# A change to a kernel

A Trainium2 kernel in raw Bass. Each change is traced through the code before it is run; then its result is given, and at the end why.

## The inputs

The reference program's inputs, by name, type and shape:

~~~text
x: float32 [1, 2048, 256]
ctx_1024: float32 [1, 1601, 256]
mask_1x1xSxS2_ik0: int32 [1, 1, 2048, 1601]
L0_attn_Wq: float32 [256, 256]
L0_attn_Wk: float32 [256, 256]
L0_attn_Wv: float32 [256, 256]
L0_attn_q_gamma: float32 [16]
L0_attn_q_beta: float32 [16]
L0_attn_k_gamma: float32 [16]
L0_attn_k_beta: float32 [16]
L0_attn_Wo: float32 [256, 256]
L0_attn_bo: float32 [256]
L0_xattn_Wq: float32 [256, 256]
L0_xattn_bq: float32 [256]
L0_xattn_Wk: float32 [256, 256]
L0_xattn_bk: float32 [256]
L0_xattn_Wv: float32 [256, 256]
L0_xattn_bv: float32 [256]
L0_xattn_Wo: float32 [256, 256]
L0_xattn_bo: float32 [256]
L0_ffn_weight: float32 [256, 256]
L0_ffn_bias: float32 [256]
L1_attn_w_attn: float32 [768, 256]
L1_attn_b_attn: float32 [768]
L1_attn_w_proj: float32 [256, 256]
L1_attn_b_proj: float32 [256]
L1_attn_w_fc: float32 [1024, 256]
L1_attn_b_fc: float32 [1024]
L1_attn_w_mlp_proj: float32 [256, 1024]
L1_attn_b_mlp_proj: float32 [256]
L1_xattn_q_w: float32 [256, 256]
L1_xattn_q_b: float32 [256]
L1_xattn_k_w: float32 [256, 256]
L1_xattn_k_b: float32 [256]
L1_xattn_v_w: float32 [256, 256]
L1_xattn_v_b: float32 [256]
L1_xattn_o_w: float32 [256, 256]
L1_xattn_o_b: float32 [256]
L1_ffn_gate_w: float32 [8, 256]
L1_ffn_gate_bias: float32 [8]
L1_ffn_w1: float32 [8, 512, 256]
L1_ffn_w2: float32 [8, 256, 512]
L1_ffn_w3: float32 [8, 512, 256]
L1_ffn_sw1: float32 [512, 256]
L1_ffn_sw2: float32 [256, 512]
L1_ffn_sw3: float32 [512, 256]
~~~

## The kernel

This version passes the check below. Parts that the changes do not touch are left out, as marked.

~~~python
from contextlib import ExitStack, contextmanager
import numpy as np
import concourse.bass as bass
from concourse import mybir
F32 = mybir.dt.float32
BF16 = mybir.dt.bfloat16
F32R = mybir.dt.float32r
I32 = mybir.dt.int32
I16 = mybir.dt.int16
FP8 = mybir.dt.float8e4
ALU = mybir.AluOpType
ACT = mybir.ActivationFunctionType
AX = mybir.AxisListType.X
RMAX = bass.bass_isa.ReduceOp.max
P = 128
S = 2048
S2 = 1601
D = 256
H = 16
HD = D // H
NT = S // P
NT2 = -(-S2 // P)
NC = D // P
CH = 512
HALF = S // 2
# ... lines 26 to 29 left out
NE = 9
INTER = 512
# ... lines 32 to 38 stand in the diff
@contextmanager
def phase(nc):
    number = nc.next_id()
    turns = PHASES_SO_FAR[id(nc)] = PHASES_SO_FAR.get(id(nc), 0) + 1
    first = FIRST_SEMAPHORE + PHASE_SEMAPHORES * (turns % 2)
    sems = []
    def sem(name):
        assert len(sems) < PHASE_SEMAPHORES
        sems.append(nc.alloc_semaphore(name=f"{name}_{number}", num=first + len(sems)))
        return sems[-1]
    yield sem
    nc.clear_and_free_semaphores(sems)
# ... lines 51 to 53 left out
    def __init__(self, eng, sem, start=0):
        self.eng, self.sem, self.n = eng, sem, start
# ... lines 56 to 59 left out
def load_phase(nc, e):
    with phase(nc) as sem:
        loaded = sem("loaded")
        with nc.Block() as block:
            @block.sync
            def _(sp):
                pairs = [(e.ident, e.d["ident"])]
                pairs += [(e.wide[:, i * P:(i + 1) * P], e.d[n]) for i, n in enumerate(("masked", "upper", "lower"))]
                pairs += [(e.xT, e.d["xT"].rearrange("(k p) t -> p k t", p=P))]
                for dst, src in pairs:
                    sp.dma_start(dst, src).then_inc(loaded, 16)
                sp.wait_ge(loaded, 16 * len(pairs))
            @block.vector
            def _(dve):
                nc.vector.memset(e.ones_row, 1.0)
                nc.vector.memset(e.eps5, 1e-5)
                nc.vector.memset(e.eps10, 1e-10)
                dve.wait_ge(loaded, 16 * 5)
# ... lines 78 to 114 stand in the diff
    for kt, (a, n) in enumerate(k_tiles):
        for half in range(2):
            first = max(0, a - half * HALF) if causal else 0
            if first < HALF:
                slots.append((kt, n, half, first, causal and a // HALF == half, half == 1))
    ns = len(slots)
# ... lines 121 to 124 left out
    nu = len(units)
    pieces_max = max(u[1] for u in units) + 1
    M_BANKS, S_FIRST, O_BANK, P_SLOTS = 3, 3, 7, 4
# ... lines 128 to 135 left out
    turn = max(n for n in range(ns) if sum(width[n + 1:ns - 2]) >= lead)
# ... lines 137 to 141 left out
    before = {n: share[ring[i - 1]] if i else 0 for i, n in enumerate(ring)}
    early_units = share[ns - 1]
    with ExitStack() as held, phase(nc) as sem:
        number = nc.next_id()
        slots_memory = held.enter_context(nc.sbuf_tensor(f"parts_{number}", [P, SLOTS * 5 * CH // 2], F32))[:, :]
        rest = slots_memory[:, 0:SLOTS * CH].rearrange("p (i n) -> p i n", i=SLOTS)
        parts = slots_memory[:, SLOTS * CH:].bitcast(BF16).rearrange("p (i s n) -> p i s n", i=SLOTS, s=3)
        stacks = [held.enter_context(nc.sbuf_tensor(f"stack{i}_{number}", [P, 2 * S], BF16))[:, :] for i in range(3)]
# ... lines 150 to 152 left out
        unit_ready, unit_used, parts_set = sem("unit_ready"), sem("unit_used"), sem("parts_set")
        s_ready, exp_done, pv_done = sem("s_ready"), sem("exp_done"), sem("pv_done")
        front_made, v_kept, v_shifted, o_copied = sem("front_made"), sem("v_kept"), sem("v_shifted"), sem("o_copied")
        loaded, high, rest_made, middle, low = (sem(n) for n in ("loaded", "high", "rest_made", "middle", "low"))
# ... lines 157 to 165 stand in the diff
            return e.ps[:, first:first + 2, :].rearrange("p a b -> p (a b)")
        def front_bank(item):
            return e.ps[:, S_FIRST + place[item] % FRONT, :]
        def store(eng, i):
            job, dst, o, a, n = work[i]
            eng.wait_ge(high, i + 1)
            eng.wait_ge(middle, i + 1)
            eng.wait_ge(low, i + 1)
            eng.dma_start(dst[8 * o:8 * o + 8, :, :, a:a + n].rearrange("h d s t -> (h d) s t"),
                          parts[:, i % SLOTS, :, 0:n]).then_inc(stored[i % SLOTS], 16)
# ... lines 176 to 178 left out
        def quarter(j, rows=32):
            return slice(32 * j, 32 * j + rows)
        with nc.Block() as block:
            @block.sync
            def _(sp):
# ... lines 184 to 195 left out
                def place_max(h):
                    b = h % 3
                    sp.wait_ge(max_chain, MAX_STEPS * (h + 1))
# ... lines 199 to 203 left out
                    sp.wait_ge(max_out, 32 * (h + 1))
# ... lines 205 to 214 stand in the diff
                    sp.dma_start(dst, src).then_inc(ahead_in, 16)
                for i in range(0, len(work), 2):
                    store(sp, i)
                    if i == n_first + 2:
                        stored_until(sp, n_first)
# ... lines 220 to 225 stand in the diff
                        load(h + 2)
                    if h:
                        keep_out(h - 1)
                    if h + 1 < H:
                        place_max(h + 1)
# ... lines 231 to 241 stand in the diff
                    store(pool, i)
                pool.wait_ge(ahead_in, 16 * len(ahead))
                if v_bias:
                    if loads:
                        pool.wait_ge(loaded, 16 * len(loads))
                    shift = e.bv_row.rearrange("p (h d) -> p h d", h=H)
                    for t, (a, n) in enumerate(k_tiles):
# ... lines 249 to 258 stand in the diff
                    staged = 0
# ... lines 260 to 273 left out
                if select:
                    for h in range(H):
                        for n, (kt, rows, half, first, diagonal, last) in enumerate(slots):
                            if diagonal:
                                pool.wait_ge(exp_done, h * ns + n + 1)
# ... lines 279 to 290 stand in the diff
                    act.wait_ge(front_made, place["cut", i] + 1)
                    if i >= SLOTS:
                        act.wait_ge(stored[i % SLOTS], 16 * (i // SLOTS))
                    nc.scalar.activation(parts[:, i % SLOTS, 0, 0:n], front_bank(("cut", i))[:, 0:n], ACT.Identity,
                                         bias=0.0 if bias is None else bias[:, o:o + 1]).then_inc(high, 1)
                def cut_middle(i):
                    n = work[i][-1]
                    act.wait_ge(rest_made, i + 1)
                    nc.scalar.activation(parts[:, i % SLOTS, 1, 0:n], rest[:, i % SLOTS, 0:n], ACT.Copy).then_inc(middle, 1)
# ... lines 300 to 313 left out
                for h in range(H):
                    for n, (kt, rows, half, first, diagonal, last) in enumerate(slots):
                        g = h * ns + n
                        tile = h * nk + kt
                        act.wait_ge(s_ready, g + 1)
                        if tile >= P_SLOTS:
                            act.wait_ge(pv_done, tile - P_SLOTS + 1)
                        nc.scalar.activation(e.prob[tile % P_SLOTS][0:rows, half * HALF + first:(half + 1) * HALF],
                                             S_PS(g)[0:rows, first:HALF], ACT.Exp, scale=Q_SCALE).then_inc(exp_done, 1)
# ... lines 323 to 328 stand in the diff
                    f = place[kind, i]
# ... lines 330 to 332 left out
                    bank = front_bank((kind, i))
# ... lines 334 to 392 left out
                def product(h, n):
# ... lines 394 to 398 left out
                    if kt == 0 and h:
                        pe.wait_ge(o_copied, h)
                    weights = e.prob[tile % P_SLOTS].rearrange("p (b j q) -> p b j q", j=4, q=P)
                    for j in range(4):
# ... lines 403 to 405 left out
                        end = kt == (12 + j if causal else nk - 1)
# ... lines 407 to 412 stand in the diff
                    made(kind, i)
                for u in range(nu):
# ... lines 415 to 417 left out
                pe.wait_ge(v_kept, nk)
                if v_bias:
                    pe.wait_ge(v_shifted, nk)
# ... lines 421 to 425 left out
                for h in range(H):
                    for n in range(ns):
# ... lines 428 to 433 left out
                        middle = -(-len(now) // 2)
                        for u in now[:middle]:
                            unit(turned, u)
                        if slots[n][5]:
# ... lines 438 to 443 stand in the diff
                    (w, bias, src), dst, o, a, n = work[i]
                    bank = front_bank(("cut", i))[:, 0:n]
                    dve.wait_ge(high, i + 1)
                    if i >= SLOTS:
                        dve.wait_ge(low, i - SLOTS + 1)
# ... lines 449 to 474 left out
                def finish_max(h, step):
# ... lines 476 to 483 left out
                    elif step == 2:
                        made = nc.vector.scalar_tensor_tensor(out=e.mrest, in0=e.mfin, scalar=-1.0, in1=high,
# ... lines 486 to 488 left out
                    elif step == 4:
                        made = nc.vector.tensor_tensor(low, e.mrest, middle, ALU.subtract)
                    elif step == 5:
                        if h:
# ... lines 493 to 498 stand in the diff
                if loads:
                    dve.wait_ge(loaded, 16 * len(loads))
# ... lines 501 to 505 left out
                for b in range(3):
                    nc.vector.memset(ks[b][KQ:KM, 0:keys], 1.0).then_inc(stack_set, 1)
                for m in e.mpart:
                    nc.vector.memset(m, -3.0e38).then_inc(parts_set, 1)
                nc.vector.memset(e.values[:, :, :, HD], 1.0).then_inc(parts_set, 1)
# ... lines 511 to 515 left out
                for h in range(1, H):
                    for u in range(nu):
# ... lines 518 to 525 stand in the diff
    groups = NT // G
    with phase(nc) as sem:
        loaded, made, centred, squared, spread, rooted, inverse, scaled = (sem(n) for n in (
            "loaded", "made", "centred", "squared", "spread", "rooted", "inverse", "scaled"))
        x_in = sem("x_in")
        chain_sem, pool_sem, spread_tables = sem("chain"), sem("pool_chain"), sem("spread_tables")
# ... lines 532 to 543 left out
            def _(sp):
                for dst, src in loads[:2]:
                    sp.dma_start(dst, src.rearrange("(k p) o -> p k o", p=P)).then_inc(loaded, 16)
                for dst, src in loads[2:]:
                    sp.dma_start(dst, src).then_inc(loaded, 16)
                for dst, name in small:
                    sp.dma_start(dst, e.d[name].partition_broadcast(P)).then_inc(loaded, 16)
                sp.dma_start(e.x_nat, e.d["x"].rearrange("(t p) c -> p t c", p=P)).then_inc(x_in, 16)
                sp.wait_ge(x_in, 16)
            @block.tensor
            def _(pe):
                pe.wait_ge(loaded, 16 * n_loads)
                for g in range(groups):
                    if g >= 2:
                        pe.wait_ge(centred, g - 1)
                    for i in range(G):
                        t = g * G + i
                        for c in range(NC):
                            last = nc.tensor.matmul(e.ps[:, (g % 2) * G + i, :], e.xT[:, c, t * P:(t + 1) * P],
                                                    e.w_a[:, c, :], start=(c == 0), stop=(c == NC - 1))
                    last.then_inc(made, 1)
            @block.scalar
            def _(act):
                for g in range(groups):
                    act.wait_ge(centred, g + 1)
                    if g >= 2:
                        act.wait_ge(spread, g - 1)
                    nc.scalar.activation(e.r_sq[g % 2], e.r_xc[g % 2], ACT.Square).then_inc(squared, 1)
                    act.wait_ge(spread, g + 1)
                    nc.scalar.activation(e.r_std[g % 2], e.r_var[g % 2], ACT.Sqrt, bias=e.eps5, scale=1.0 / HD).then_inc(rooted, 1)
            @block.gpsimd
            def _(pool):
                chain = Chain(pool, pool_sem)
                for g in range(groups):
                    pool.wait_ge(inverse, g + 1)
                    xc = e.r_xc[g % 2]
                    chain.link(nc.gpsimd.tensor_tensor(rows(xc), rows(xc), e.r_inv[g % 2].unsqueeze(2).broadcast_to([P, N, HD]), ALU.mult))
                    four = xc.rearrange("p (t c) -> p t c", t=G)
                    if g == 0:
                        pool.wait_ge(spread_tables, 1)
                    chain.link(nc.gpsimd.tensor_tensor(four, four, e.gamma.unsqueeze(1).broadcast_to([P, G, 2 * D]), ALU.mult))
                    nc.gpsimd.tensor_tensor(four, four, e.beta.unsqueeze(1).broadcast_to([P, G, 2 * D]), ALU.add).then_inc(scaled, 1)
# ... lines 586 to 626 left out
def output_phase(nc, e, loads, products, addend, bias_row, total, normed, eps, scale=None, turn=True, prefetch=()):
    with phase(nc) as sem:
        loaded, made, used, biased = sem("loaded"), sem("made"), sem("used"), sem("biased")
        measured, rooted, chain_sem = sem("measured"), sem("rooted"), sem("chain")
        normed_sem, turned, fetched = sem("normed"), sem("turned"), sem("fetched")
        groups = [(c, g) for g in range(NT // 4) for c in range(NC)] if turn else []
        with nc.Block() as block:
# ... lines 634 to 638 left out
            def _(sp):
                for d, s in loads:
                    sp.dma_start(d, s).then_inc(loaded, 16)
                for d, s in prefetch:
                    sp.dma_start(d, s).then_inc(fetched, 16)
                if prefetch:
                    sp.wait_ge(fetched, 16 * len(prefetch))
            @block.gpsimd
            def _(pool):
                if bias_row is not None and scale is None:
                    for t in range(NT):
                        nc.gpsimd.tensor_tensor(total[:, t, :], addend[:, t, :], bias_row, ALU.add).then_inc(biased, 1)
# ... lines 651 to 699 left out
            def _(act):
                act.wait_ge(measured, 1)
                nc.scalar.activation(e.std, e.mv[:, :, 1], ACT.Sqrt, bias=eps).then_inc(rooted, 1)
                for b in range(0, len(groups), 2):
                    act.wait_ge(turned, b + 1)
# ... lines 705 to 720 stand in the diff
                nc.gpsimd.partition_all_reduce(e.amax_all, e.amax, P, RMAX).then_inc(reduced, 1)
            @block.vector
            def _(dve):
# ... lines 724 to 730 stand in the diff
                chain.link(nc.vector.tensor_scalar(e.amax_all, e.amax_all, 1e-12, None, ALU.max))
                chain.link(nc.vector.reciprocal(e.qscale, e.amax_all))
                chain.link(nc.vector.tensor_scalar(e.qscale, e.qscale, 448.0, 448.0, ALU.mult, ALU.min))
                chain.link(nc.vector.reciprocal(e.descale, e.qscale))
                chain.link(nc.vector.tensor_tensor(e.descale2, e.descale[:, 0:1], e.descale[:, 1:2], ALU.mult))
                for pair in range(0, len(jobs), 2):
# ... lines 737 to 752 left out
                    both(lambda src, dst, which, v, m: nc.vector.tensor_tensor(v, v, m, ALU.add))
                    both(lambda src, dst, which, v, m: nc.vector.tensor_tensor(dst, v, m, ALU.subtract))
# ... lines 755 to 773 stand in the diff
                        if g >= 4:
                            pe.wait_ge(act_done, g - 3)
# ... lines 776 to 778 left out
                        last.then_inc(up_ready, 1)
                def down(i):
                    pe.wait_ge(act_done, (i + 1) * nf)
                    for t in range(4):
# ... lines 783 to 789 left out
                        last.then_inc(down_ready, 1)
# ... lines 791 to 793 left out
                        down(i - 1)
# ... lines 795 to 801 stand in the diff
                    for f in range(nf):
                        act.wait_ge(up_ready, i * nf + f + 1)
                        nc.scalar.activation(e.hT[i % 2][:, f, :], e.ps[:, (i * nf + f) % 4, :], ACT.Gelu_apprx_tanh,
                                             bias=e.b_fc[:, f:f + 1]).then_inc(act_done, 1)
            @block.vector
# ... lines 807 to 816 stand in the diff
    nch = S // CH
    FIRST_SHARED = 2
    LATE = E // 2
    with phase(nc) as sem, nc.sbuf_tensor(f"w2_{nc.next_id()}", [P, E * ni * D], F32) as w2_memory, \
            nc.sbuf_tensor(f"shared_h_{nc.next_id()}", [P, ni * CH], F32) as h_memory:
# ... lines 822 to 824 left out
        logits_made, centred, exped, chain_sem, chosen = (sem(n) for n in ("logits_made", "centred", "exped", "chain", "chosen"))
        ranked, tiles_known, x_kept_out = sem("ranked"), sem("tiles_known"), sem("x_kept_out")
        rows_set, columns_set, summed, listed = sem("rows_set"), sem("columns_set"), sem("summed"), sem("listed")
# ... lines 828 to 835 left out
        measured, rooted, shifted, normed_sem, stored = (sem(n) for n in ("measured", "rooted", "shifted", "normed", "stored"))
# ... lines 837 to 846 left out
        def out_bank(i):
            return e.ps[:, 6 + i % 2, 0:D]
# ... lines 849 to 1140 left out
                def keep_out(i):
                    dve.wait_ge(out_ready, i + 1)
                    if i >= 2:
                        dve.wait_ge(y_out[i % 2], 16 * (i // 2))
                    nc.vector.tensor_copy(e.pair_y[i % 2], out_bank(i)).then_inc(out_kept, 1)
# ... lines 1146 to 1206 left out
def build(nc, dram, out):
    e = Env()
    e.d, e.out = dram, out
    with ExitStack() as ctx, ExitStack() as early:
        def sb(name, cols, dt=F32, rows=P, until=ctx):
            return until.enter_context(nc.sbuf_tensor(name, [rows, cols], dt))[:, :]
        def dr(name, shape, dt):
            return nc.dram_tensor(name, shape, dt, kind="Internal").ap()
# ... lines 1215 to 1221 stand in the diff
            return ap.rearrange("p (k n) -> p k n", k=NC)
        e.x_nat = natural(sb("x_nat", NT * D))
        e.xT = halves(sb("xT", NC * S))
        e.cn = natural(sb("cn", NT * D))
        values = sb("vall", NT * H * (HD + 1))
        e.vall = natural(values[:, 0:NT * D])
        e.values = values.rearrange("p (t h d) -> p t h d", t=NT, h=H)
        e.osb = [sb(f"osb{i}", CH) for i in range(2)]
        e.ident = sb("ident", P)
        e.ident16, e.big16 = sb("ident16", P, BF16), sb("big16", P, BF16)
        e.upper16, e.lower16 = sb("upper16", P, BF16), sb("lower16", P, BF16)
        e.b_row = sb("b_row", D)
# ... lines 1234 to 1236 left out
        e.mpart = [sb(f"mpart{i}", NT * 4).rearrange("p (t i) -> p t i", i=4) for i in range(2)]
# ... lines 1238 to 1244 stand in the diff
        e.std, e.rstd = sb("std", NT), sb("rstd", NT)
        small = sb("small", 16)
        e.eps5, e.eps10 = small[:, 0:1], small[:, 1:2]
        e.amax, e.amax_all = small[:, 2:4], small[:, 4:6]
        e.qscale, e.descale, e.descale2 = small[:, 8:10], small[:, 10:12], small[:, 12:13]
        e.ps = ctx.enter_context(nc.psum_tensor("ps", [P, 8, CH], F32))
# ... lines 1251 to 1254 left out
        arena = sb("arena", 19500, until=early)
# ... lines 1256 to 1265 stand in the diff
        e.mask_one = arena[:, at:at + NT2 * S // 4].bitcast(FP8).rearrange("p (t n) -> p t n", t=NT2)
        e.mask_stage = wbuf
        e.wide = arena[:, 0:3 * P]
        a = 0
        def take(n):
            nonlocal a
            a += n
            return arena[:, a - n:a]
# ... lines 1274 to 1289 left out
        e.w_fc = take(NC * FF).rearrange("p (k n) -> p k n", k=NC)
# ... lines 1291 to 1296 stand in the diff
        e.sw1, e.sw3 = (shared[:, i * NC * INTER:(i + 1) * NC * INTER].rearrange("p (k n) -> p k n", k=NC) for i in range(2))
# ... lines 1298 to 1337 left out
        def expert_loads():
            each = NC * INTER
            loads = [(e.w13[:, (2 * x + i) * each:(2 * x + i + 1) * each].rearrange("p (k n) -> p k n", k=NC),
                      dram[f"moe_w{2 * i + 1}"][x * D:(x + 1) * D, :].rearrange("(k p) o -> p k o", p=P))
                     for x in range(E) for i in range(2)]
            loads += [(dst, dram[name][E * rows:NE * rows, :].rearrange("(k p) o -> p k o", p=P))
                      for dst, name, rows in ((e.sw1, "moe_w1", D), (e.sw3, "moe_w3", D), (e.sw2, "moe_w2", INTER))]
            return loads
        d = dram
        def mat(dst, name):
            return dst, d[name].rearrange("(k p) o -> p k o", p=P)
        def row(dst, name):
# ... lines 1350 to 1362 stand in the diff
                                        start=(c == 0), stop=(c == NC - 1))
            return last
        wq_a, wk_a = e.w_a[:, :, 0:D], e.w_a[:, :, D:2 * D]
        first_cross = ["L0_xattn_" + n for n in ("Wq", "bq", "Wk", "bk", "Wv", "bv", "Wo", "bo")]
        second_cross = ["L1_xattn_" + n for n in ("q_w", "q_b", "k_w", "k_b", "v_w", "v_b", "o_w", "o_b")]
        def cross_weights(names):
# ... lines 1369 to 1390 stand in the diff
                     turn=False,
                     prefetch=[(e.w_a, w[:, 0:2 * D].rearrange("(k p) o -> p k o", p=P)),
# ... lines 1393 to 1395 left out
                               (e.bv_row, b[2 * D:3 * D].partition_broadcast(P))])
# ... lines 1397 to 1409 stand in the diff
               "L1_attn_w_fc", "L1_attn_w_mlp_proj", "L1_ffn_gate_w"]
_PLAIN = ["L0_attn_q_gamma", "L0_attn_q_beta", "L0_attn_k_gamma", "L0_attn_k_beta", "L0_attn_bo",
# ... lines 1412 to 1415 left out
def constants():
    f = np.float32
    rows, cols = np.arange(P)[:, None], np.arange(P)[None, :]
# ... lines 1419 to 1421 left out
    E = NE - 1
# ... lines 1423 to 1447 left out
        both = np.concatenate([a["L1_ffn_" + name], a["L1_ffn_s" + name][None]])
# ... lines 1449 to 1457 left out
~~~

## The check

Each version is built for the chip and then run in the instruction-level simulator with its race detector on. The run must end, and the outputs must be finite and agree with the reference within bounds. A version can fail by a data race, a semaphore race, a deadlock, NaN or inf, wrong values, a read of memory that it has not written, or a refusal by the build. The simulator fills memory that was never written with NaN and refuses most reads of bytes that still belong to an earlier tile.

## Change 1, to the kernel above

~~~diff
--- before.py
+++ after.py
@@ -32,7 +32,7 @@
 MASKED = -float(2 ** 30)
 SLOTS = 4
 PAIR_TILES = (2 * S + (NE - 1) * (P - 1)) // P
-FIRST_SEMAPHORE, PHASE_SEMAPHORES = 150, 50
+FIRST_SEMAPHORE, PHASE_SEMAPHORES = 146, 54
 PHASES_SO_FAR = {}
 def tiles(n, w):
     return [(a, min(w, n - a)) for a in range(0, n, w)]
@@ -78,37 +78,8 @@
                 nc.vector.tensor_copy(e.ident16, e.ident)
                 for i, dst in enumerate((e.big16, e.upper16, e.lower16)):
                     nc.vector.tensor_copy(dst, e.wide[:, i * P:(i + 1) * P])
-def merge_phase(nc, e):
-    with phase(nc) as sem, nc.sbuf_tensor(f"rec_{nc.next_id()}", [P, NC * S], F32) as rec_memory:
-        sums_in, rec_made, rec_out = sem("sums_in"), sem("rec_made"), sem("rec_out")
-        pieces = [(c, a) for a in range(0, S, HALF) for c in range(NC)]
-        heads_in, rec_in = ([sem(f"{n}{i}") for i in range(len(pieces))] for n in ("heads_in", "rec_in"))
-        rec = rec_memory[:, :].rearrange("p (k t) -> p k t", k=NC)
-        with nc.Block() as block:
-            def of_heads(c, rows, a):
-                return e.od[8 * c:8 * c + 8, rows, a:a + HALF]
-            @block.sync
-            def _(sp):
-                sp.dma_start(e.sums, e.od[:, HD, :].rearrange("h (b n) -> h b n", b=8)).then_inc(sums_in, 16)
-                for i, (c, a) in enumerate(pieces):
-                    sp.dma_start(e.cn_T[:, c, a:a + HALF], of_heads(c, slice(0, HD), a)).then_inc(heads_in[i], 16)
-                sp.wait_ge(rec_made, 1)
-                sp.dma_start(e.rd.rearrange("h (b n) -> h b n", b=8), e.sums).then_inc(rec_out, 16)
-                sp.wait_ge(rec_out, 16)
-                for i, (c, a) in enumerate(pieces):
-                    src = e.rd[8 * c:8 * c + 8, a:a + HALF].unsqueeze(1).broadcast_to([8, HD, HALF])
-                    sp.dma_start(rec[:, c, a:a + HALF], src).then_inc(rec_in[i], 16)
-            @block.vector
-            def _(dve):
-                dve.wait_ge(sums_in, 16)
-                nc.vector.reciprocal(e.sums, e.sums).then_inc(rec_made, 1)
-                for i, (c, a) in enumerate(pieces):
-                    dve.wait_ge(heads_in[i], 16)
-                    dve.wait_ge(rec_in[i], 16)
-                    nc.vector.tensor_tensor(e.xT[:, c, a:a + HALF], e.cn_T[:, c, a:a + HALF],
-                                            rec[:, c, a:a + HALF], ALU.mult)
-def attention_phase(nc, e, keys, causal, masked, loads, query, key, value, ahead, add_bias=True, masks_ahead=False,
-                    select=False, later=()):
+def attention_phase(nc, e, keys, causal, masked, loads, query, key, value, ahead, projection, normed, eps, kept=None,
+                    masks_ahead=False, select=False, later=(), prefetch=()):
     k_tiles = tiles(keys, P)
     nk = len(k_tiles)
     slots = []
@@ -157,9 +128,29 @@
         stored = [sem(f"stored{i}") for i in range(SLOTS)]
         o_out = [sem(f"o_out{i}") for i in range(2)]
         later_in, pads_set = sem("later_in"), sem("pads_set")
+        sums_in, rec_made, rec_out, scaled = sem("sums_in"), sem("rec_made"), sem("rec_out"), sem("scaled")
+        rec_in = [sem(f"rec_in{c}") for c in range(NC)]
+        biased, o_weights_in, sums_spread, inverted = sem("biased"), sem("o_weights_in"), sem("sums_spread"), sem("inverted")
+        last_scaled, summed, measured, rooted = sem("last_scaled"), sem("summed"), sem("measured"), sem("rooted")
+        inverse, centre, normed_sem, counted = sem("inverse"), sem("centre"), sem("normed"), sem("counted")
+        turned_back, fetched = sem("turned_back"), sem("fetched")
         ahead_in, mask_in, mask_chain, selected = sem("ahead_in"), sem("mask_in"), sem("mask_chain"), sem("selected")
         v_weights, v_source, v_bias = value
         O_PS = e.ps[:, O_BANK, :]
+        heads_out = [slots_memory[:, c * S:(c + 1) * S] for c in range(NC)]
+        at = NC * S
+        w_out = slots_memory[:, at:at + NC * D].rearrange("p (k n) -> p k n", k=NC)
+        w_last = slots_memory[:, at + NC * D:at + NC * D + D]
+        sums = [slots_memory[:, at + NC * D + D + c * P:at + NC * D + D + c * P + w] for c, w in enumerate((P, P - HD))]
+        last_row, shift = sums[0], slots_memory[:, SLOTS * 5 * CH // 2 - NT:]
+        rec = [stacks[1 + c].bitcast(F32) for c in range(NC)]
+        rows_of, heads_of = (P, P - HD), (slice(0, 8), slice(8, H - 1))
+        residual = e.x_nat if kept is None else kept
+        PAIR_BANKS = (1, 2, 3, 4, 5, 6, O_BANK, 0)
+        EARLY_PAIRS = 2
+        of_O = e.osb[(H - 1) % 2]
+        def out_bank(t):
+            return e.ps[:, PAIR_BANKS[t // 2], (t % 2) * D:(t % 2) * D + D]
         MAX_STEPS = 6
         def S_PS(g):
             first = S_FIRST + 2 * (g % 2)
@@ -205,10 +196,28 @@
                     sp.dma_start(qs[b][KQ:KM, :], e.md[0:3].rearrange("s t c -> s (t c)")).then_inc(max_in, 16)
                 def keep_out(h):
                     sp.wait_ge(o_copied, h + 1)
+                    src = e.osb[h % 2]
+                    row = h % 8 * HD
                     for j in range(4):
-                        sp.dma_start(e.od[h].rearrange("d (b j c) -> d b j c", j=4, c=P)[:, :, j, :],
-                                     e.osb[h % 2][quarter(j, HD + 1), :].rearrange("d (b c) -> d b c", c=P)
-                                     ).then_inc(o_out[h % 2], 16)
+                        sp.dma_start(heads_out[h // 8][row:row + HD, :].rearrange("d (b j c) -> d b j c", j=4, c=P)[:, :, j, :],
+                                     src[quarter(j, HD), :].rearrange("d (b c) -> d b c", c=P)).then_inc(o_out[h % 2], 16)
+                    sp.dma_start(e.sd[h].rearrange("(b j c) -> j b c", j=4, c=P),
+                                 src[HD:P:32, :].rearrange("j (b c) -> j b c", c=P)).then_inc(o_out[h % 2], 16)
+                def heads_stored(count):
+                    for b in range(2):
+                        sp.wait_ge(o_out[b], 80 * len(range(b, count, 2)))
+                def load_sums(c):
+                    heads_stored(heads_of[c].stop)
+                    sp.dma_start(sums[c], e.sd[heads_of[c]].rearrange("h s -> (h s)").rearrange("(p n) -> p n", p=P)).then_inc(sums_in, 16)
+                def store_inverse(c):
+                    sp.wait_ge(rec_made, c + 1)
+                    sp.dma_start(e.rd[heads_of[c]].rearrange("h s -> (h s)").rearrange("(p n) -> p n", p=P), sums[c]).then_inc(rec_out, 16)
+                def load_inverse(c):
+                    sp.wait_ge(rec_out, 16 * (c + 1))
+                    sp.wait_ge(s_ready, (14 + c) * ns)
+                    for a in range(0, S, HALF):
+                        src = e.rd[heads_of[c], a:a + HALF].unsqueeze(1).broadcast_to([rows_of[c] // HD, HD, HALF])
+                        sp.dma_start(rec[c][0:rows_of[c], a:a + HALF], src).then_inc(rec_in[c], 16)
                 for dst, src in loads:
                     sp.dma_start(dst, src).then_inc(loaded, 16)
                 for dst, src in ahead:
@@ -220,6 +229,8 @@
                         load(0)
                 stored_until(sp, len(work))
                 load(1)
+                for dst, src in [(w_out, projection)] + [(w_last[quarter(j, HD)], projection[P - HD:P, 1, :]) for j in range(4)]:
+                    sp.dma_start(dst, src).then_inc(o_weights_in, 16)
                 place_max(0)
                 for h in range(H):
                     if h + 2 < H:
@@ -231,11 +242,24 @@
                     if h >= 2:
                         for dst, src in later[2 * h - 4:2 * h - 2]:
                             sp.dma_start(dst, src).then_inc(later_in, 16)
-                keep_out(H - 1)
+                    if h == 9:
+                        load_sums(0)
+                    elif h == 11:
+                        store_inverse(0)
+                    elif h == 14:
+                        load_inverse(0)
+                load_sums(1)
+                store_inverse(1)
+                load_inverse(1)
                 sp.wait_ge(later_in, 16 * len(later))
                 sp.wait_ge(ahead_in, 16 * len(ahead))
-                for b in range(2):
-                    sp.wait_ge(o_out[b], 64 * (H // 2))
+                sp.wait_ge(pv_done, H * nk)
+                if masks_ahead:
+                    sp.wait_ge(mask_chain, NT + 2 * NT2)
+                for dst, src in prefetch:
+                    sp.dma_start(dst, src).then_inc(fetched, 16)
+                if prefetch:
+                    sp.wait_ge(fetched, 16 * len(prefetch))
             @block.gpsimd
             def _(pool):
                 for i in range(1, len(work), 2):
@@ -249,10 +273,12 @@
                         pool.wait_ge(v_kept, t + 1)
                         nc.gpsimd.tensor_tensor(e.values[0:n, t, :, 0:HD], e.values[0:n, t, :, 0:HD],
                                                 shift[0:n], ALU.add).then_inc(v_shifted, 1)
-                if add_bias:
+                def add_bias(t):
+                    nc.gpsimd.tensor_tensor(residual[:, t, :], e.x_nat[:, t, :], e.b_row, ALU.add).then_inc(biased, 1)
+                if not select:
                     pool.wait_ge(exp_done, 1)
                     for t in range(NT):
-                        nc.gpsimd.tensor_tensor(e.x_nat[:, t, :], e.x_nat[:, t, :], e.b_row, ALU.add)
+                        add_bias(t)
                 if masks_ahead:
                     pool.wait_ge(front_made, len(front))
                     chain, given = Chain(pool, mask_chain), e.mask_stage.bitcast(I32)
@@ -279,12 +305,13 @@
                                 crossed = e.prob[(h * nk + kt) % P_SLOTS][:, kt * P:(kt + 1) * P]
                                 nc.gpsimd.affine_select(crossed, crossed, [[1, P]], ALU.is_ge, 0.0, base=0,
                                                         channel_multiplier=-1).then_inc(selected, 1)
+                        add_bias(h)
             @block.scalar
             def _(act):
                 def copy_out(h):
                     act.wait_ge(pv_done, (h + 1) * nk)
                     if h >= 2:
-                        act.wait_ge(o_out[h % 2], 64 * (h // 2))
+                        act.wait_ge(o_out[h % 2], 80 * (h // 2))
                     nc.scalar.activation(e.osb[h % 2], O_PS, ACT.Copy).then_inc(o_copied, 1)
                 def cut_high(i):
                     (w, bias, src), dst, o, a, n = work[i]
@@ -323,6 +350,25 @@
                         if n == 0 and h:
                             copy_out(h - 1)
                 copy_out(H - 1)
+                nc.scalar.activation(e.std, e.eps5.broadcast_to([P, NT]), ACT.Sqrt).then_inc(rooted, 1)
+                act.wait_ge(rooted, 1)
+                for g in range(NT // 4):
+                    four = slice(4 * g, 4 * g + 4)
+                    act.wait_ge(measured, g + 1)
+                    nc.scalar.activation(e.std[:, four], e.mv[:, four, 1], ACT.Sqrt, bias=eps).then_inc(rooted, 1)
+                    if kept is not None:
+                        for t in range(4 * g, 4 * g + 4, 2):
+                            both = e.ps[:, PAIR_BANKS[t // 2], :].rearrange("p (t c) -> p t c", t=2)
+                            nc.scalar.activation(kept[:, t:t + 2, :], both, ACT.Copy)
+                    act.wait_ge(centre, g + 1)
+                    for t in range(4 * g, 4 * g + 4):
+                        nc.scalar.activation(normed[:, t, :], out_bank(t), ACT.Identity, scale=e.rstd[:, t:t + 1],
+                                             bias=shift[:, t:t + 1]).then_inc(normed_sem, 1)
+                    if g:
+                        act.wait_ge(turned_back, 2 * g - 1)
+                        nc.scalar.activation(e.xT[:, 0, (g - 1) * CH:g * CH], e.ps[:, PAIR_BANKS[2 * g - 2], :], ACT.Copy)
+                act.wait_ge(turned_back, 2 * g + 1)
+                nc.scalar.activation(e.xT[:, 0, g * CH:(g + 1) * CH], e.ps[:, PAIR_BANKS[2 * g], :], ACT.Copy)
             @block.tensor
             def _(pe):
                 def made(kind, i):
@@ -407,6 +453,24 @@
                         last = nc.tensor.matmul(O_PS[quarter(j, HD + 1), b0 * P:CH], e.values[0:rows, kt, h, :],
                                                 weights[0:rows, b0:4, j, :], start=(kt == 0), stop=end)
                     last.then_inc(pv_done, 1)
+                def open_totals(t):
+                    bank = e.ps[:, PAIR_BANKS[t // 2], :]
+                    nc.tensor.matmul(bank, e.ident, residual[:, t:t + 2, :].rearrange("p t c -> p (t c)"), start=True, stop=False)
+                    for i in range(2):
+                        add_heads(t + i, 0)
+                def add_heads(t, c):
+                    if c and t == 0:
+                        pe.wait_ge(scaled, 2 * NC)
+                    rows = rows_of[c]
+                    nc.tensor.matmul(out_bank(t), heads_out[c][0:rows, t * P:(t + 1) * P], w_out[0:rows, c, :],
+                                     start=False, stop=False)
+                def turn_back(g):
+                    pe.wait_ge(normed_sem, 4 * g + 4)
+                    for c in range(NC):
+                        bank = e.ps[:, PAIR_BANKS[2 * g + c], :]
+                        for i in range(4):
+                            last = nc.tensor.transpose(bank[:, i * P:(i + 1) * P], normed[:, 4 * g + i, c * P:(c + 1) * P], e.ident)
+                        last.then_inc(turned_back, 1)
                 for kind, i in front:
                     if loads and (kind, i) == front[len(work) if work[0][0][0] is None else 0]:
                         pe.wait_ge(loaded, 16 * len(loads))
@@ -438,6 +502,34 @@
                             product(h, n)
                         for u in now[middle:]:
                             unit(turned, u)
+                        if h == H - 1 and n == ns - 4:
+                            pe.wait_ge(o_weights_in, 80)
+                            pe.wait_ge(biased, NT)
+                            pe.wait_ge(unit_used, H * nu)
+                            pe.wait_ge(scaled, NC)
+                            for t in range(0, 2 * EARLY_PAIRS, 2):
+                                open_totals(t)
+                for t in range(2 * EARLY_PAIRS):
+                    add_heads(t, 1)
+                pe.wait_ge(o_copied, H)
+                nc.tensor.matmul(e.ps[:, 0, :], last_row, of_O, start=True, stop=True).then_inc(sums_spread, 1)
+                pe.wait_ge(exp_done, H * ns)
+                for b in range(4):
+                    for t in range(4 * b, 4 * b + 4, 2):
+                        if t >= 2 * EARLY_PAIRS:
+                            if t == NT - 2:
+                                pe.wait_ge(inverted, 4)
+                            open_totals(t)
+                            add_heads(t, 1)
+                            add_heads(t + 1, 1)
+                    pe.wait_ge(last_scaled, b + 1)
+                    for j in range(4):
+                        t = 4 * b + j
+                        nc.tensor.matmul(out_bank(t), of_O[quarter(j, HD), b * P:(b + 1) * P], w_last[quarter(j, HD), :],
+                                         start=False, stop=True).then_inc(summed, 1)
+                    if b:
+                        turn_back(b - 1)
+                turn_back(3)
             @block.vector
             def _(dve):
                 def cut_rest(i):
@@ -493,6 +585,40 @@
                             dve.wait_ge(max_out, 32 * h)
                         made = nc.vector.transpose(e.mturn, e.mneg)
                     made.then_inc(max_chain, 1)
+                def invert(c):
+                    dve.wait_ge(sums_in, 16 * (c + 1))
+                    nc.vector.reciprocal(sums[c], sums[c]).then_inc(rec_made, 1)
+                def scale(c):
+                    dve.wait_ge(rec_in[c], 16 * NC)
+                    rows = rows_of[c]
+                    for a in range(0, S, HALF):
+                        nc.vector.tensor_tensor(heads_out[c][0:rows, a:a + HALF], heads_out[c][0:rows, a:a + HALF],
+                                                rec[c][0:rows, a:a + HALF], ALU.mult).then_inc(scaled, 1)
+                def invert_last(b):
+                    if b == 0:
+                        dve.wait_ge(sums_spread, 1)
+                    turn = e.scrap_last[:, b * P:(b + 1) * P]
+                    nc.vector.reciprocal(turn, e.ps[:, 0, chunks[b]]).then_inc(inverted, 1)
+                    dve.wait_ge(inverted, b + 1)
+                    nc.vector.tensor_tensor(of_O[:, chunks[b]], of_O[:, chunks[b]], turn, ALU.mult).then_inc(last_scaled, 1)
+                def measure(g):
+                    for t in range(4 * g, 4 * g + 4):
+                        dve.wait_ge(summed, t + 1)
+                        nc.vector.bn_stats(e.stats[:, t, :], out_bank(t)).then_inc(counted, 1)
+                    for t in range(4 * g, 4 * g + 4):
+                        dve.wait_ge(counted, t + 1)
+                        last = nc.vector.bn_aggr(e.mv[:, t, :], e.stats[:, t, :])
+                    last.then_inc(measured, 1)
+                def centre_of(g):
+                    four = slice(4 * g, 4 * g + 4)
+                    dve.wait_ge(rooted, g + 2)
+                    nc.vector.reciprocal(e.rstd[:, four], e.std[:, four]).then_inc(inverse, 1)
+                    dve.wait_ge(inverse, g + 1)
+                    nc.vector.scalar_tensor_tensor(out=shift[:, four], in0=e.mv[:, four, 0], scalar=-1.0, in1=e.rstd[:, four],
+                                                   op0=ALU.mult, op1=ALU.mult).then_inc(centre, 1)
+                def keep_turned(g):
+                    dve.wait_ge(turned_back, 2 * g + 2)
+                    nc.vector.tensor_copy(e.xT[:, 1, g * CH:(g + 1) * CH], e.ps[:, PAIR_BANKS[2 * g + 1], :])
                 if keys % P:
                     for b in range(3):
                         nc.vector.memset(ks[b][:, keys:nk * P], 1.0).then_inc(pads_set, 1)
@@ -518,8 +644,31 @@
                         if u < MAX_STEPS:
                             finish_max(h - 1, u)
                         unit(h, u)
+                        if h == 12 and u == MAX_STEPS:
+                            invert(0)
                 for step in range(MAX_STEPS):
                     finish_max(H - 1, step)
+                scale(0)
+                nc.vector.tensor_copy(last_row.rearrange("p (j r) -> p j r", j=4),
+                                      e.ident.rearrange("p (j r) -> p j r", j=4)[:, :, HD:HD + 1].broadcast_to([P, 4, P // 4]))
+                invert(1)
+                scale(1)
+                chunks = [slice(b * P, (b + 1) * P) for b in range(4)]
+                invert_last(0)
+                invert_last(1)
+                measure(0)
+                invert_last(2)
+                centre_of(0)
+                measure(1)
+                invert_last(3)
+                centre_of(1)
+                measure(2)
+                centre_of(2)
+                keep_turned(0)
+                measure(3)
+                centre_of(3)
+                for g in range(1, 4):
+                    keep_turned(g)
 def rope_phase(nc, e):
     G = 4
     N = G * 2 * H
@@ -705,16 +854,12 @@
                     keep(nc.scalar.activation, b, func=ACT.Copy)
 def fp8_phase(nc, e):
     with phase(nc) as sem:
-        loaded, amax, chain_sem, reduced = sem("loaded"), sem("amax"), sem("chain"), sem("reduced")
+        amax, chain_sem, reduced = sem("amax"), sem("chain"), sem("reduced")
         piece_done, piece_steps = [sem(f"piece_done{k}") for k in range(2)], [0, 0]
         with nc.Block() as block:
             w = e.w_a[:, :, 0:D]
             jobs = [(e.xT[:, c, a:a + n], e.xq[:, c, a:a + n], 0) for c in range(NC) for a, n in tiles(S, CH)]
             jobs += [(w[:, c, :], e.wq[:, c, :], 1) for c in range(NC)]
-            @block.sync
-            def _(sp):
-                sp.dma_start(w, e.d["L0_ffn_weight"].rearrange("(k p) o -> p k o", p=P)).then_inc(loaded, 16)
-                sp.dma_start(e.b_row, e.d["L0_ffn_bias"].partition_broadcast(P)).then_inc(loaded, 16)
             @block.gpsimd
             def _(pool):
                 pool.wait_ge(amax, 2)
@@ -724,7 +869,6 @@
                 chain = Chain(dve, chain_sem)
                 nc.vector.tensor_reduce(e.amax[:, 0:1], e.x_nat.rearrange("p t c -> p (t c)"), AX, ALU.max,
                                         apply_absolute_value=True).then_inc(amax, 1)
-                dve.wait_ge(loaded, 32)
                 nc.vector.tensor_reduce(e.amax[:, 1:2], w, mybir.AxisListType.XY, ALU.max,
                                         apply_absolute_value=True).then_inc(amax, 1)
                 dve.wait_ge(reduced, 1)
@@ -755,19 +899,11 @@
 def mlp_phase(nc, e):
     nf = FF // P
     with phase(nc) as sem:
-        loaded, up_ready, act_done, down_ready, added = (sem(n) for n in (
-            "loaded", "up_ready", "act_done", "down_ready", "added"))
+        up_ready, act_done, down_ready, added = (sem(n) for n in ("up_ready", "act_done", "down_ready", "added"))
         with nc.Block() as block:
             chunks = tiles(S, CH)
-            @block.sync
-            def _(sp):
-                sp.dma_start(e.w_fc, e.d["L1_attn_w_fc"].rearrange("(k p) o -> p k o", p=P)).then_inc(loaded, 16)
-                sp.dma_start(e.w_mp, e.d["L1_attn_w_mlp_proj"].rearrange("(k p) o -> p k o", p=P)).then_inc(loaded, 16)
-                sp.dma_start(e.b_fc, e.d["L1_attn_b_fc_col"]).then_inc(loaded, 16)
-                sp.dma_start(e.b_row, e.d["L1_attn_b_mlp_proj"].partition_broadcast(P)).then_inc(loaded, 16)
             @block.tensor
             def _(pe):
-                pe.wait_ge(loaded, 64)
                 def up(i, a):
                     for f in range(nf):
                         g = i * nf + f
@@ -795,7 +931,6 @@
                 down(len(chunks) - 1)
             @block.scalar
             def _(act):
-                act.wait_ge(loaded, 64)
                 for i in range(len(chunks)):
                     if i >= 2:
                         act.wait_ge(down_ready, (i - 1) * 4)
@@ -807,10 +942,10 @@
             def _(dve):
                 for t in range(NT):
                     dve.wait_ge(down_ready, t + 1)
-                    nc.vector.tensor_tensor(e.vall[:, t, :], e.vall[:, t, :], e.ps[:, 4 + t % 4, 0:D],
+                    nc.vector.tensor_tensor(e.middle[:, t, :], e.middle[:, t, :], e.ps[:, 4 + t % 4, 0:D],
                                             ALU.add).then_inc(added, 1)
                     dve.wait_ge(added, t + 1)
-                    nc.vector.tensor_tensor(e.x_nat[:, t, :], e.x_nat[:, t, :], e.vall[:, t, :], ALU.add)
+                    nc.vector.tensor_tensor(e.x_nat[:, t, :], e.x_nat[:, t, :], e.middle[:, t, :], ALU.add)
 def moe_phase(nc, e):
     E = NE - 1
     ni = INTER // P
@@ -1215,7 +1350,7 @@
         e.qd, e.kd = (dr(n, (H, HD, 3, S), BF16) for n in ("q_parts", "k_parts"))
         e.md = dr("max_parts", (4, NT, P), BF16)
         e.xd, e.ys = dr("tokens", (S, D), F32), dr("pairs_out", (PAIR_TILES * P, D), F32)
-        e.od, e.rd = dr("heads_out", (H, HD + 1, S), F32), dr("sums_inverse", (H, S), F32)
+        e.sd, e.rd = dr("sums", (H, S), F32), dr("sums_inverse", (H, S), F32)
         def natural(ap):
             return ap.rearrange("p (t c) -> p t c", c=D)
         def halves(ap):
@@ -1238,7 +1373,7 @@
         e.ones_row = sb("ones_row", P, F32, 1)
         e.mfin = sb("mfin", NT)
         e.mneg, e.mturn, e.mrest = sb("mneg", 4 * NT, BF16), sb("mturn", 4 * NT, BF16), sb("mrest", NT)
-        e.sums = e.osb[0][:, 0:H * S // P]
+        e.scrap_last = e.osb[0]
         e.scrap = sb("scrap", 4 * CH, BF16).rearrange("p (s n) -> p s n", s=4)
         e.stats = sb("stats", NT * 6).rearrange("p (t s) -> p t s", s=6)
         e.mv = sb("mv", NT * 2).rearrange("p (t s) -> p t s", s=2)
@@ -1256,10 +1391,8 @@
         wbuf = sb("wbuf", 4 * 2 * D, until=early)
         e.w_a = halves(wbuf[:, 0:1024])
         e.w_v = halves(wbuf[:, 1024:1536])
-        e.w_o = halves(wbuf[:, 1536:2048])
         flat = [m.rearrange("p k t -> p (k t)") for m in (e.xT, e.cn)]
         e.prob = [m[:, i * S:(i + 1) * S] for m in flat for i in range(2)]
-        e.cn_T = flat[1].rearrange("p (k t) -> p k t", k=NC)
         e.ctxT = flat[1][:, 0:NC * S2].rearrange("p (k n) -> p k n", k=NC)
         e.mask_add = arena[:, 0:NT * S2 // 2].bitcast(BF16).rearrange("p (t n) -> p t n", t=NT)
         at = NT * S2 // 2
@@ -1291,6 +1424,7 @@
         e.w_mp = take(FF // P * D).rearrange("p (k n) -> p k n", n=D)
         e.hT = [take(FF // P * CH).rearrange("p (f n) -> p f n", n=CH) for _ in range(2)]
         e.b_fc = take(FF // P)
+        e.middle = natural(take(NT * D))
         E = NE - 1
         e.w13 = arena[:, 0:E * 2 * NC * INTER]
         shared = arena[:, E * 2 * NC * INTER:][:, 0:3 * NC * INTER]
@@ -1350,13 +1484,6 @@
             return dst, d[name].partition_broadcast(P)
         def col(dst, name):
             return dst, d[name + "_col"]
-        def from_xT(w):
-            def products(t, bank):
-                for c in range(NC):
-                    last = nc.tensor.matmul(bank, e.xT[:, c, t * P:(t + 1) * P], w[:, c, :],
-                                            start=(c == 0), stop=(c == NC - 1))
-                return last
-            return products
         def quantised(t, bank):
             for c in range(NC):
                 last = nc.tensor.matmul(bank, e.xq[:, c, t * P:(t + 1) * P], e.wq[:, c, :],
@@ -1369,22 +1496,18 @@
             wq, bq, wk, bk, wv, bv = names[:6]
             return [(e.ctxT, d["ctxT"].rearrange("(k p) t -> p k t", p=P)), mat(wq_a, wq), mat(wk_a, wk),
                     col(e.bq_col, bq), col(e.bk_col, bk), mat(e.w_v, wv), row(e.bv_row, bv)]
-        def cross(names, masked, later=()):
+        def cross(names, masked, later=(), prefetch=()):
             wo, bo = names[6:]
             attention_phase(nc, e, S2, False, masked, [],
                             (wq_a, e.bq_col, e.xT), (wk_a, e.bk_col, e.ctxT), (e.w_v, e.ctxT, True),
-                            [mat(e.w_o, wo), row(e.b_row, bo)], later=later)
-            merge_phase(nc, e)
-            output_phase(nc, e, [], from_xT(e.w_o), e.x_nat, None, e.x_nat, e.x_nat, e.eps5)
+                            [row(e.b_row, bo)], mat(None, wo)[1], e.x_nat, e.eps5, later=later, prefetch=prefetch)
         load_phase(nc, e)
         rope_phase(nc, e)
         attention_phase(nc, e, S, True, False, [mat(e.w_v, "L0_attn_Wv")],
                         (None, None, e.qkn[:, :, 0:D]), (None, None, e.qkn[:, :, D:2 * D]), (e.w_v, e.xT, False),
-                        [row(e.b_row, "L0_attn_bo")], masks_ahead=True)
-        merge_phase(nc, e)
-        output_phase(nc, e, [mat(e.w_o, "L0_attn_Wo")], from_xT(e.w_o),
-                     e.x_nat, None, e.x_nat, e.x_nat, e.eps5, prefetch=cross_weights(first_cross))
-        cross(first_cross, True)
+                        [row(e.b_row, "L0_attn_bo")], mat(None, "L0_attn_Wo")[1], e.x_nat, e.eps5, masks_ahead=True,
+                        prefetch=cross_weights(first_cross))
+        cross(first_cross, True, prefetch=[mat(wq_a, "L0_ffn_weight"), row(e.b_row, "L0_ffn_bias")])
         fp8_phase(nc, e)
         w, b = d["L1_attn_w_attn"], d["L1_attn_b_attn"]
         output_phase(nc, e, [], quantised, e.x_nat, e.b_row, e.x_nat, e.x_nat, e.eps5, scale=e.descale2,
@@ -1397,13 +1520,12 @@
         output_phase(nc, e, [], None, None, None, e.x_nat, e.cn, e.eps10)
         attention_phase(nc, e, S, True, False, [],
                         (wq_a, e.bq_col, e.xT), (wk_a, e.bk_col, e.xT), (e.w_v, e.xT, True),
-                        [mat(e.w_o, "L1_attn_w_proj"), row(e.b_row, "L1_attn_b_proj")], add_bias=False, select=True)
-        merge_phase(nc, e)
-        output_phase(nc, e, [], from_xT(e.w_o),
-                     e.x_nat, e.b_row, e.vall, e.cn, e.eps10)
+                        [row(e.b_row, "L1_attn_b_proj")], mat(None, "L1_attn_w_proj")[1], e.cn, e.eps10, kept=e.middle,
+                        select=True, prefetch=[mat(e.w_fc, "L1_attn_w_fc"), mat(e.w_mp, "L1_attn_w_mlp_proj"),
+                                               col(e.b_fc, "L1_attn_b_fc"), row(e.b_row, "L1_attn_b_mlp_proj")])
         mlp_phase(nc, e)
         output_phase(nc, e, [], None, None, None, e.x_nat, e.x_nat, e.eps5, prefetch=cross_weights(second_cross))
-        cross(second_cross, False, expert_loads())
+        cross(second_cross, False, later=expert_loads())
         moe_phase(nc, e)
 _TRANSPOSED = ["L0_attn_Wq", "L0_attn_Wk", "L0_attn_Wv", "L0_attn_Wo", "L0_xattn_Wq", "L0_xattn_Wk",
                "L0_xattn_Wv", "L0_xattn_Wo", "L0_ffn_weight", "L1_attn_w_attn", "L1_attn_w_proj",
~~~

### Trace

1. Hunks in order.
- Semaphore window: 146 and 54 per phase.
- `merge_phase` removed; `attention_phase` gains `projection, normed, eps, kept, prefetch`.
- About 26 new semaphores; `heads_out`, `w_out`, `w_last`, `sums`, `shift` inside `slots_memory`; `rec` over `stacks[1]` and `stacks[2]`; `PAIR_BANKS` over all eight banks.
- SP: `keep_out` now issues five DMAs into SBUF and `e.sd`; sums and inverses go through DRAM; prefetch at the end.
- Pool: `add_bias(t)` increments `biased`, at once or per head when `select`.
- ACT: Sqrt, normalise, copies to `e.xT`.
- PE: `open_totals`, `add_heads`, last-head products, `turn_back`.
- DVE: `invert`, `scale`, `invert_last`, statistics.
- fp8 and MLP phases lose their loads; `e.vall` becomes `e.middle` there. `e.sums`, `e.w_o`, `e.cn_T` go; `e.scrap_last = e.osb[0]`.

2. Semaphore numbers: 146 + 2*54 = 254, below 256. Printed names in the attention phase come to 47; names such as `stack_set`, `max_chain`, `max_in` and `max_out` are made in lines left out. Seven places remain under the assert. That total cannot be formed.

3. Does the new layout fit `slots_memory`, 4*5*512/2 = 5120 columns? Heads 0..4096, `w_out` to 4608, `w_last` to 4864, `sums[0]` to 4992, `sums[1]` (112 wide) to 5104, `shift` 5104..5120. It fits exactly. The old tenants `parts` and `rest` are finished before the first write, because `stored_until(sp, len(work))` precedes both the weight DMAs and `keep_out`.

4. Can `load_sums(0)` at h = 9 be met by the wrong increments? It waits for `80 * 4 = 320` on each `o_out`, and head 8 has already been issued on `o_out[0]`. That issue waited `o_copied >= 9`, and `copy_out(8)` waited `o_out[0] >= 320`, so head 8 cannot fill in for an earlier head. After the loop, heads 0..14 give 640 and 560, which `heads_stored(15)` asks for.

5. Is there a cycle around `invert(0)`? DVE does it at h = 12, u = 6, waiting on the SP DMA of h = 9. SP at h = 9 needs `place_max(10)`, finished in DVE h = 11. SP's `rec_made` wait at h = 11 comes after `place_max(12)`, whose steps belong to DVE h = 13, past the invert. No cycle there.

6. `rec[0]` overlays `stacks[1]`, last used by head 13; `s_ready >= 14*ns` covers it. `rec[1]` overlays `stacks[2]`, head 14, covered by `15*ns`. `rec_in` gets two DMAs, 32, which is `16 * NC`.

7. The matmul on `last_row` contracts all 128 partitions of `of_O`, including rows 17..31 of each quarter that no product writes. Does NaN enter there? DVE's `nc.vector.memset(O_PS, 0.0)` clears all of bank 7 before the first product, so the rows that no product writes hold zeros and the zero weights do no harm. `last_row` reuses `sums[0]` after `rec_out` and `rec_in` have been waited for.

8. `e.scrap_last` is `osb[0]`, read by head 14's DMAs; `invert(1)` waits `sums_in >= 32`, issued after `heads_stored(15)`. Closed by that line.

9. The PE waits inserted at `h == H - 1 and n == ns - 4` need each producer traced.
- `o_weights_in` 80: five DMAs issued before head 0.
- `unit_used` H*nu: DVE finishes its units without needing these PE instructions.
- `scaled` 2: `scale(0)` needs `rec_in[0]`, SP h = 14, needing only `s_ready` 14*ns.
- `biased` NT = 16: two producers, according to `select`.

10. Without `select`, the pool waits `exp_done >= 1` and adds all sixteen tiles. The first attention and both cross attentions pass this point.

11. With `select=True` (the L1 self-attention), the pool runs, for each h, the loop over `slots` with `pool.wait_ge(exp_done, h * ns + n + 1)` on diagonal ones, and only after that loop `add_bias(h)`. Slots for causal: kt 0..7 give two each, kt 8..15 one each, so ns = 24. Head 0 gives `biased` 1 after its slot 23, head 7 gives 8, head 15 gives 16. For h = 15, diagonal slots include n = 20, 21, 22, 23 (kt 12..15, all with `a // HALF == half == 1`). The sixteenth increment therefore needs `exp_done >= 15*24 + 24 = 384`.

12. Who makes exp 384? ACT waits `s_ready >= 384`, the score matmul of slot 23, on PE. PE stops at the end of n = 20, waiting for `biased >= 16`. Has slot 23's score already been issued there? The issue lines (428 to 433) are left out. `S_PS(g)` has only two buffers, `S_FIRST + 2 * (g % 2)`: score 383 (counting g from 0) overwrites score 381, slot 21, so it must follow the exp of slot 21. Running two ahead at n = 20 reaches slot 22 only; slot 23 would take a three-slot lead over a double buffer. On that reading the score stands behind the wait in PE's in-order stream.

13. The circle: PE waits for `biased` 16; pool waits for `exp_done` 384; ACT waits for `s_ready` 384; PE would issue it after the wait. Nothing else increments `biased`. It does not depend on timing.

14. Remaining places. Prefetch into `ctxT` over `prob[2]` and `prob[3]` follows `pv_done` H*nk, and `b_row` is rewritten only after PE has seen all `biased`. `col(e.b_fc, "L1_attn_b_fc")` resolves to the same `_col` name as before. The K = 16 products at rows 32j put two row tiles in one bank back to back; the Trainium skill's PSUM page warns that different row tiles may not write one bank at the same time, and software must order them. That is a possible conflict, and whether the simulator checks it is not shown.

15. Weighing: the cycle in the L1 attention is met on every schedule unless the unseen issue code leads by three slots, which two buffers make unlikely. The row-tile conflict is only possible. The forecast is a hang at PE's `biased` wait in head 15 of the `select` attention.

Verdict before the run: it deadlocks (chance of passing: 14 in 100).

### Result

The version failed with a data race.

~~~text
PsumBankConflict: PSUM bank conflict (core 0): PE WRITE(ps) and the earlier PE WRITE(ps) both use PSUM bank 1, partitions 0-31, and nothing orders them: the earlier instruction is PE instruction #8236 and engine PE is only synchronized with PE instructions through #8235. PSUM collision: two Tensor Engine matmuls from different row tiles (stationary operands at SBUF partitions 0 and 32, tiling mode 32x128) write the same PSUM bank quadrant (partitions 0-127 and 0-127) without ordering. The PE array runs different row tiles of one tiling mode concurrently; on trn2 this is NRT error 1004 (PSUM_COLLISION) at 4 or more fp32 columns per matmul and silently wrong sums at 1-2 columns.
Prior Instruction I-11877 :  PE Matmult wait:S[last_scaled_303]>=1 out=[dt.float32@ps_set+512:[[4096, 128], [1, 256]]] in=[dt.float32@parts_304_set+4608:[[5120, 16], [1, 256]], dt.float32@osb1_set:[[512, 16], [1, 128]]] start_tensor_calc=False stop_tensor_calc=True tile_size=(32, 128) tile_position=(0, 0)  update:S[summed_303]++1
Current Instruction I-11878 :  PE Matmult out=[dt.float32@ps_set+768:[[4096, 128], [1, 256]]] in=[dt.float32@parts_304_set+168448:[[5120, 16], [1, 256]], dt.float32@osb1_set+16384:[[512, 16], [1, 128]]] start_tensor_calc=False stop_tensor_calc=True tile_size=(32, 128) tile_position=(32, 0)  update:S[summed_303]++1
~~~

## Trying a fix

Step 14 named it: I-11877 and I-11878, row tiles 0 and 32, write bank 1 unordered. Odd j must wait for `summed`. `measure` shares the slip: it reads a pair's bank before its odd product. Steps 11 to 13's likely `biased` circle is cut too.

~~~diff
--- before.py
+++ after.py
@@ -300,4 +300,5 @@
                 if select:
                     for h in range(H):
+                        add_bias(h)
                         for n, (kt, rows, half, first, diagonal, last) in enumerate(slots):
                             if diagonal:
@@ -306,5 +307,4 @@
                                 nc.gpsimd.affine_select(crossed, crossed, [[1, P]], ALU.is_ge, 0.0, base=0,
                                                         channel_multiplier=-1).then_inc(selected, 1)
-                        add_bias(h)
             @block.scalar
             def _(act):
@@ -526,4 +526,6 @@
                     for j in range(4):
                         t = 4 * b + j
+                        if j % 2:
+                            pe.wait_ge(summed, t)
                         nc.tensor.matmul(out_bank(t), of_O[quarter(j, HD), b * P:(b + 1) * P], w_last[quarter(j, HD), :],
                                          start=False, stop=True).then_inc(summed, 1)
@@ -604,5 +606,5 @@
                 def measure(g):
                     for t in range(4 * g, 4 * g + 4):
-                        dve.wait_ge(summed, t + 1)
+                        dve.wait_ge(summed, t + 2 - t % 2)
                         nc.vector.bn_stats(e.stats[:, t, :], out_bank(t)).then_inc(counted, 1)
                     for t in range(4 * g, 4 * g + 4):
~~~

Before odd t exactly t products have raised `summed`, so each pair's second write follows its first. DVE then waits for 2, 4 up to 16, all inside its own group of four, so no circle forms. With `add_bias(h)` ahead of the slots, the sixteenth `biased` needs no exp of head 15. The risks left are an early write into `e.middle`, if left-out code uses those bytes, and later faults the stopped run never reached. Chance of passing: 66 in 100.

The patched version stopped with an error in the simulator.

~~~text
RuntimeError: I-11879: start=False matmul into ps outside an open accumulation group in that PSUM bank (none started, already stopped, or the data belongs to another group): missing start=True?
~~~

### A second try, on top of the first

The first fault is gone and one that it hid now shows. The collision no longer stops the run; the new message complains of a `start=False` matmul in a bank without an open accumulation group. `open_totals` starts one group over a whole bank with `e.ident`, for tiles t and t + 1. The product of even j carries `stop=True` on its half, which ends the group, and the odd product, likely I-11879 since the former numbers were I-11877 and I-11878 and a wait now stands between, finds it stopped. Change 1 wrote that flag. The group must end at the pair's last product, so only odd j may stop. A second `start=True` would discard the sums. The other `start=False` products in the new printed code carry `stop=False`.

~~~diff
--- before.py
+++ after.py
@@ -529,5 +529,5 @@
                             pe.wait_ge(summed, t)
                         nc.tensor.matmul(out_bank(t), of_O[quarter(j, HD), b * P:(b + 1) * P], w_last[quarter(j, HD), :],
-                                         start=False, stop=True).then_inc(summed, 1)
+                                         start=False, stop=j % 2 == 1).then_inc(summed, 1)
                     if b:
                         turn_back(b - 1)
~~~

Each bank now has one start, by the identity product, and one stop, by its odd last product, and `measure` already waits for that odd product before it reads either half. No count or wait changes. The risk is that the simulator keeps the stop by columns, leaving the even half open, though the message speaks of the bank. Later phases, among them the `select` attention, have not been reached either. Chance of passing: 66 in 100.

The patched version passed the check.

The run passed with four changes together: the wait before odd products, the pair-wise `measure` wait, the single stop per pair and the earlier `add_bias(h)`. It was not run on a chip. The fault is cured: the two last products of a pair no longer overlap. Moving `add_bias(h)` rests on left-out issue lines and is not proven needed. The forecast's "Each bank now has one start" is false: in bank 0 the `last_row` product starts and stops a group first.

## Why change 1 failed

The deciding rule stands on the Trainium skill's PSUM page and in the first message: different row tiles of one tiling mode may not write one bank × quadrant at the same time, and software must order them. Program order is no cure, since tiles overlap. Before change 1, `from_xT` contracted all 128 partitions of `e.xT`, so those output products never split the array into row tiles.

The first fault hid a second. In the simulator these `start=False` matmuls need a group that is still open in the bank × quadrants they write, and `stop=True` closes it for the bank × quadrants it writes, not for its columns alone. Two tiles that share one start therefore share one stop.

A chip would be harmed by the first fault: the page measured error 1004 at four or more fp32 columns, and these products have 256. The early stop is different: the page measured no effect of `last_mm` on hardware, so the second try answers the simulator's rule and mends nothing that a chip was measured to do wrong.

The trace in hindsight. Step 14 reached the fault but called it "a possible conflict, and whether the simulator checks it is not shown". It already had two row tiles in one bank back to back with no wait between, so the page's rule decided it. Step 15 then ranked it below the hang, though the same products run in every attention phase and the `select` phase comes after earlier ones, as `build` prints.

The hang of steps 11 to 13 leaned on unprinted issue lines. It is likely real, but no run tested it: the first message stopped the run before the `select` phase, and the patched version moves `add_bias(h)` ahead of the slots, so `biased` 16 no longer waits for head 15.

Two places went unvisited. `stop=True` on the even product ended the group that `open_totals` had opened for both tiles; the second run showed it. `dve.wait_ge(summed, t + 1)` let `bn_stats` read the even half of a bank while PE wrote the odd half, which the PSUM rule forbids between two engines; no run reported this one by itself.

Step 1's "About 26 new semaphores" is 20. Step 9's "needing only `s_ready` 14*ns" is too short: `load_inverse(0)` also waits for `rec_out`, and at h = 14 `place_max(15)` waits for `max_chain` before it in SP's order.

To carry over. When a change makes small-K matmuls on operands at different 32-partition starts, work out each output's bank: two from different row tiles that share a bank × quadrant without a wait can collide on trn2. Check readers of one half of a bank against PE writes to the other half likewise. Where one start opens a bank for several tiles, let only the last product there stop it.
